# A change to a kernel

A Trainium2 kernel in raw Bass. Each change is traced through the code before it is run; then its result is given, and at the end why.

## The inputs

From the reference program:

~~~python
kernel_name = 'mk_gps_d2_gnn_r8_1b6e70'
~~~

The reference program's inputs, by name, type and shape:

~~~text
x: float32 [2500, 256]
src: int32 [42500]
dst: int32 [42500]
edge_type_8: int32 [42500]
L0_gnn_basis: float32 [4, 256, 256]
L0_gnn_comp: float32 [8, 4]
L0_gnn_loop_weight: float32 [256, 256]
L0_gnn_bias_param: float32 [256]
L0_mix_Wqkv: float32 [768, 256]
L0_mix_bqkv: float32 [768]
L0_mix_Wproj: float32 [256, 256]
L0_mix_bproj: float32 [256]
L0_mix_temperature: float32 [1, 8, 1, 1]
L0_ffn_gate_w: float32 [256, 8]
L0_ffn_gate_b: float32 [8]
L0_ffn_W1: float32 [8, 256, 512]
L0_ffn_b1: float32 [8, 512]
L0_ffn_W2: float32 [8, 512, 256]
L0_ffn_b2: float32 [8, 256]
L1_gnn_W: float32 [8, 256, 64]
L1_gnn_a: float32 [8, 128]
L1_gnn_Wo: float32 [512, 256]
L1_gnn_bo: float32 [256]
L1_mix_Wq: float32 [256, 256]
L1_mix_Wkv: float32 [512, 256]
L1_mix_Wproj: float32 [256, 256]
L1_mix_bproj: float32 [256]
L1_ffn_Wr: float32 [256, 8]
L1_ffn_br: float32 [8]
L1_ffn_W1: float32 [8, 256, 256]
L1_ffn_b1: float32 [8, 256]
L1_ffn_g1: float32 [8, 256]
L1_ffn_be1: float32 [8, 256]
L1_ffn_m1: float32 [8, 256]
L1_ffn_v1: float32 [8, 256]
L1_ffn_W2: float32 [8, 256, 256]
L1_ffn_b2: float32 [8, 256]
L1_ffn_g2: float32 [8, 256]
L1_ffn_be2: float32 [8, 256]
L1_ffn_m2: float32 [8, 256]
L1_ffn_v2: float32 [8, 256]
L1_ffn_Wo: float32 [8, 256, 256]
L1_ffn_bo: float32 [8, 256]
~~~

## The kernel

This version passes the check below. Parts that the changes do not touch are left out, as marked.

~~~python
from contextlib import ExitStack, contextmanager
import concourse.bass as bass
from concourse import mybir
F32 = mybir.dt.float32
F16 = mybir.dt.float16
I32 = mybir.dt.int32
ALU = mybir.AluOpType
ACT = mybir.ActivationFunctionType
AX = mybir.AxisListType.X
ds = bass.ds
P = 128
N = 2500
T = -(-N // P)
NP = T * P
LAST = N - (T - 1) * P
D = 256
K = D // P
E = 42500
# ... lines 19 to 24 left out
H = 8
DH = D // H
SUP = 2
UN = 6
NSUP = (E + T * (SUP * P - 1)) // (SUP * P)
NSUP = -(-NSUP // UN) * UN
NSLOT = NSUP * SUP
LN_EPS = 1e-5
QUAD = (DH // 2 + 1) * DH
FEAT = QUAD + DH + 1
FS = [(s * P, min(P, FEAT - s * P)) for s in range(-(-FEAT // P))]
GT = 4
NG = T // GT
class Link:
    def __init__(self, eng, sem):
        self.eng, self.sem, self.base, self.k = eng, sem, 0, 0
    def inc(self, ins):
        ins.then_inc(self.sem, 1)
        self.k += 1
# ... lines 44 to 47 left out
    def loop(self, n, per):
        start = self.base + self.k
        with self.eng.Fori(0, n) as i:
            self.base, self.k = start + i * per, 0
            yield i
            assert self.k == per, f"{self.k} steps in a round, not {per}"
        self.base, self.k = start + n * per, 0
def hold(eng, sem, value, held):
    eng.wait_ge(sem, value)
    eng.sem_inc(held, 1)
class Store:
    pass
def tensors(nc, ctx):
    def sb(name, shape, dt=F32):
        return ctx.enter_context(nc.sbuf_tensor(name, shape, dt))
    def ps(name, shape, dt=F32):
        return ctx.enter_context(nc.psum_tensor(name, shape, dt))
    sems = []
    def sem(name):
        sems.append(nc.alloc_semaphore(name))
        return sems[-1]
# ... lines 69 to 83 left out
    link(dve.scalar_tensor_tensor(out=s[:, :, 3], in0=s[:, :, 0], scalar=0.25, in1=s[:, :, 0], op0=ALU.mult, op1=ALU.mult))
# ... lines 85 to 87 left out
        sb, ps, sem = tensors(nc, ctx)
# ... lines 89 to 108 left out
        base = sb("base", [P, T])
# ... lines 110 to 117 left out
        consts = sem("consts")
        dv = sem("dv")
# ... lines 120 to 213 left out
def front0(nc, io, st):
    with ExitStack() as ctx:
        sb, ps, sem = tensors(nc, ctx)
# ... lines 217 to 247 left out
        dv = sem("dv1")
# ... lines 249 to 289 left out
        def _(dve):
# ... lines 291 to 353 left out
            scale = float(DH) ** 0.25
# ... lines 355 to 376 left out
        def _(act):
# ... lines 378 to 381 left out
            with act.Fori(0, T // 2) as i:
                for u in range(2):
                    t = 2 * i + u
                    act.wait_ge(transposed, t + 3)
                    nc.scalar.copy(xT[:, u], p_t[:, u, 0:D]).then_inc(xT_ready, 1)
                for u in range(2):
                    t = 2 * i + u
                    act.wait_ge(h_free, t + 1)
                    for q in range(4):
                        act.wait_ge(h_ready, 4 * t + q + 1)
                        nc.scalar.copy(h_out[:, u, q * 512:(q + 1) * 512], p_h[:, q % 2]).then_inc(h_copied, 1)
            act.wait_ge(ss_ready, 1)
            nc.scalar.activation(st.nrm[:, :], st.nrm[:, :], ACT.Sqrt).then_inc(nrm_ready, 1)
        @block.tensor
        def _(pe):
# ... lines 397 to 402 left out
            with pe.Fori(0, T // 2) as i:
# ... lines 404 to 410 left out
                for u in range(2):
# ... lines 412 to 425 left out
                    for j in range(CB):
                        for h in range(2):
                            last = pe.matmul(p_rec[:, h, 0:NSLOT], lo_rec[:, u, h, :, j], hi_hot[:, u, j],
                                             start=False, stop=False, skip_group_check=True)
                    last.then_inc(hot_used, 1)
# ... lines 431 to 650 stand in the diff
        w_p = sb("w_p0", [P, K, D])
        b_a = sb("b_a0", [P, D])
        b_b = sb("b_b0", [P, D])
        a = sb("a0", [P, 2, D])
        aT = sb("aT0", [P, 2, D])
# ... lines 656 to 658 left out
        dv = sem("dv3")
        a_ready = sem("a_ready0")
        held = sem("held0")
# ... lines 662 to 670 left out
            sp.dma_start(b_b[:, :], io["L0_gnn_bias_param"].partition_broadcast(P)).then_inc(w_in, 16)
        @block.gpsimd
        def _(pool):
            pool.sem_inc(a_ready, 2)
            with pool.Fori(0, T // 2) as i:
# ... lines 676 to 682 stand in the diff
            dve.wait_ge(w_in, 48)
            link(dve.tensor_tensor(b_a[:, :], b_a[:, :], b_b[:, :], ALU.add))
            x3 = st.x[:, :].rearrange("p (t d) -> p t d", t=T)
            link(dve.tensor_tensor(x3, x3, b_a[:, :].unsqueeze(1).broadcast_to([P, T, D]), ALU.add))
            dve.sem_inc(o_used, 2)
            with dve.Fori(0, T // 2) as i:
# ... lines 689 to 694 left out
        def _(act):
            act.sem_inc(aT_ready, 2)
            with act.Fori(0, T // 2) as i:
                for u in range(2):
# ... lines 699 to 701 left out
                    nc.scalar.copy(aT[:, u], p_t[:, u, 0:D]).then_inc(aT_ready, 1)
        @block.tensor
        def _(pe):
            pe.wait_ge(w_in, 48)
            pe.sem_inc(transposed, 2)
            with pe.Fori(0, T // 2) as i:
                for u in range(2):
                    t = 2 * i + u
                    pe.wait_ge(a_ready, t + 3)
# ... lines 711 to 722 left out
def normalise_and_route(nc, io, st, gate, bias, top2, tag):
    with ExitStack() as ctx:
        sb, ps, sem = tensors(nc, ctx)
# ... lines 726 to 737 left out
        sel = sb("sel" + tag, [P, 2, T, NE])
# ... lines 739 to 742 left out
        dv = sem("dv" + tag)
# ... lines 744 to 845 left out
HS = HID0 // P
BT = 4
# ... lines 848 to 852 left out
        sb, ps, sem = tensors(nc, ctx)
# ... lines 854 to 866 left out
        sel = sb("sel_m", [P, 2, T, NE])
# ... lines 868 to 881 left out
        base = sb("base_m", [P, NE])
# ... lines 883 to 893 left out
        after = sb("after_m", [1, NBM, NE])
# ... lines 895 to 901 left out
        dv = sem("dv_m")
        made = sem("made_m")
        consts = sem("consts_m")
# ... lines 905 to 914 left out
        sel_ready = sem("sel_ready_m")
# ... lines 916 to 1088 left out
def moe0(nc, io, st):
    RX = 6
    RY = 3
    with ExitStack() as ctx:
        sb, ps, sem = tensors(nc, ctx)
# ... lines 1094 to 1102 left out
        p_y = ps("p_yg", [P, 2, 512])
        gathered = [sem(f"gathered_x{r}") for r in range(RX)]
# ... lines 1105 to 1110 left out
        y_ready = sem("y_ready_g")
# ... lines 1112 to 1118 left out
            def gather(k):
                if k >= RX:
                    pool.wait_ge(x_turned, k - RX + 1)
                pool.indirect_dma_start(xg[:, k % RX], None, st.xn_table,
                                        bass.IndirectOffsetOnAxis(ap=st.from_tok[:, k:k + 1], axis=0)).then_inc(gathered[k % RX], 16)
# ... lines 1124 to 1148 left out
            def take_y(k):
                e = dve.value_load(st.block_e[0:1, k:k + 1], min_val=0, max_val=NE - 1)
                dve.wait_ge(y_ready, k + 1)
                if k >= RY:
                    dve.wait_ge(scattered, 16 * (k - RY + 1))
                dve.tensor_tensor(yb[:, k % RY], p_y[:, k % 2, 0:D], st.b2_all[:, ds(e * D, D)], ALU.add).then_inc(y_taken, 1)
                dve.wait_ge(y_taken, k + 1)
                dve.tensor_scalar(yo[:, k % RY], yb[:, k % RY], st.slot_w[:, k:k + 1], None, ALU.mult).then_inc(y_scaled, 1)
# ... lines 1157 to 1237 left out
        sb, ps, sem = tensors(nc, ctx)
# ... lines 1239 to 1265 left out
        p_kv = ps("p_kv1", [P, 512])
# ... lines 1267 to 1269 left out
        held = sem("held1")
        dv = sem("dv_front1")
# ... lines 1272 to 1469 left out
def segment_bound(nc, io, st):
    RING = 3
    with ExitStack() as ctx:
        sb, ps, sem = tensors(nc, ctx)
        rows = sb("rows_z", [P, RING, SUP, H])
        idx = sb("idx_z", [P, RING, SUP], I32)
        oh = sb("oh_z", [P, 2, SUP, P])
# ... lines 1477 to 1479 left out
        idx_ready = sem("idx_ready_z")
        held = sem("held_z")
        oh_ready = sem("oh_ready_z")
        agg_done = sem("agg_done_z")
        agg_added = sem("agg_added_z")
        gathered = [sem(f"gathered_z{r}") for r in range(RING)]
        dv = sem("dv_z")
# ... lines 1487 to 1503 left out
        def _(dve):
            link = Link(dve, dv)
            link(dve.memset(zsum[:, :], 0.0))
            def one_hot(s, u):
                dve.wait_ge(agg_done, s + 2)
                dve.tensor_tensor(oh[:, u], st.iota[:, :].unsqueeze(1).broadcast_to([P, SUP, P]),
                                  st.dloc[:, ds(s * SUP, SUP)].unsqueeze(2).broadcast_to([P, SUP, P]),
                                  ALU.is_equal).then_inc(oh_ready, 1)
            wide = dve.value_load(st.wide_flag[0:1, 0:1], min_val=0, max_val=1)
            with dve.If(wide > 0):
                dve.sem_inc(agg_added, 2)
                one_hot(0, 0)
                with dve.Fori(0, NSUP // UN) as i:
                    for c in range(UN):
# ... lines 1518 to 1520 left out
                        dve.wait_ge(agg_done, s + 4)
                        dve.wait_ge(agg_added, s + 2)
                        out = zsum[:, ds(tile * H, H)]
                        dve.tensor_tensor(out, out, p_z[:, c % 2, 0:H], ALU.add).then_inc(agg_added, 1)
                dve.wait_ge(agg_added, NSUP + 2)
# ... lines 1526 to 1542 left out
        def _(pe):
            wide = pe.value_load(st.wide_flag[0:1, 0:1], min_val=0, max_val=1)
            with pe.If(wide > 0):
                pe.sem_inc(agg_done, 3)
                with pe.Fori(0, NSUP // UN) as i:
                    for c in range(UN):
                        s, r = i * UN + c, c % RING
                        pe.wait_ge(oh_ready, s + 1)
                        pe.wait_ge(gathered[r], SUP * 16 * (2 * i + c // RING + 1))
                        pe.wait_ge(agg_added, s + 1)
# ... lines 1553 to 1562 stand in the diff
    EX = BATCH * 2 * H
    with ExitStack() as ctx:
        sb, ps, sem = tensors(nc, ctx)
        rows = sb("rows_g", [P, RING, BATCH, ROW1])
        oh = sb("oh_g", [P, RING, BATCH, P])
        ohT = sb("ohT_g", [P, 2, BATCH, P])
        node = sb("node_g", [P, 3, GR, 2 * H])
        score = sb("score_g", [P, 2, BATCH, H])
# ... lines 1571 to 1573 left out
        dv = sem("dv_g")
# ... lines 1575 to 1581 left out
        agg_done = sem("agg_done_g")
        agg_added = sem("agg_added_g")
        gathered = [sem(f"gathered_g{r}") for r in range(RING)]
        block = ctx.enter_context(nc.Block())
        @block.gpsimd
        def _(pool):
            for s in range(NBATCH):
                r = s % RING
                if s >= RING:
                    pool.wait_ge(agg_done, GR * (s - RING + 1))
                for j in range(BATCH):
                    at = s * BATCH + j
                    pool.indirect_dma_start(rows[:, r, j], None, st.g_table,
                                            bass.IndirectOffsetOnAxis(ap=st.row_src[:, at:at + 1], axis=0)).then_inc(gathered[r], 16)
        @block.vector
        def _(dve):
            link = Link(dve, dv)
            def one_hot(s):
                dve.tensor_tensor(oh[:, s % RING], st.iota[:, :].unsqueeze(1).broadcast_to([P, BATCH, P]),
                                  st.dloc[:, s * BATCH:(s + 1) * BATCH].unsqueeze(2).broadcast_to([P, BATCH, P]),
                                  ALU.is_equal).then_inc(oh_ready, 1)
            def tile_of(k):
                return dve.value_load(st.tile_of[0:1, k:k + 1], min_val=0, max_val=T - 1)
            def add_sum(k, tile):
                dve.wait_ge(agg_done, k + 1)
                if k:
                    dve.wait_ge(agg_added, k)
                out = st.acc[:, ds(tile * ROW1, ROW1)].rearrange("p (h c) -> p h c", h=2)
                dve.tensor_tensor(out, out, p_a[:, k % 2, :, 0:HALF], ALU.add).then_inc(agg_added, 1)
# ... lines 1611 to 1626 left out
            for s in range(NBATCH):
# ... lines 1628 to 1635 left out
                if GR == 2 and s >= 1:
                    tiles = [tile_of(GR * (s - 1) + g) for g in range(GR)]
# ... lines 1638 to 1644 left out
        def _(act):
            def turn(s):
# ... lines 1647 to 1704 left out
        sb, ps, sem = tensors(nc, ctx)
# ... lines 1706 to 1714 left out
        at = sb("at", [P, 2, D])
# ... lines 1716 to 1723 left out
        dv = sem("dvo")
# ... lines 1725 to 1760 left out
            def middle(t, u):
                dve.wait_ge(m_ready, t + 1)
                m = p_m[:, u, 0:2 * (P + 4)].rearrange("p (c n) -> p c n", c=2)
                d = d_m[:, u].rearrange("p (c g) -> p c g", c=2)
                link(dve.tensor_scalar(d, m[:, :, P:], 1e-6, None, ALU.max))
                link(dve.reciprocal(d_m[:, u], d_m[:, u]))
                dve.wait_ge(at_turned, t + 1)
                for c in range(2):
                    last = dve.tensor_tensor(at[:, u, c * P:(c + 1) * P].rearrange("p (g e) -> p g e", g=4),
                                             m[:, c, 0:P].rearrange("p (g e) -> p g e", g=4),
                                             d[:, c].unsqueeze(2).broadcast_to([P, 4, DH]), ALU.mult)
                last.then_inc(at_ready, 1)
# ... lines 1773 to 1857 left out
def ffn1(nc, io, st):
    with ExitStack() as ctx:
        sb, ps, sem = tensors(nc, ctx)
# ... lines 1861 to 1867 left out
        p_y = ps("p_yf", [P, 2, BT, D])
        b_in = sem("b_in_f")
        dv = sem("dv_ffn")
# ... lines 1871 to 1879 left out
        y_ready = sem("y_ready_f")
        y_used = sem("y_used_f")
# ... lines 1882 to 1967 left out
        def _(pe):
# ... lines 1969 to 1977 left out
            def first(n):
                e, at = n % NE, (n // NE) * BT * P
# ... lines 1980 to 1996 left out
            def bias(n):
# ... lines 1998 to 2000 left out
                for j in range(BT):
                    r, at = rows(n, j), ((n // NE) * BT + j) * P
# ... lines 2003 to 2024 left out
def finish(nc, io, st):
    with ExitStack() as ctx:
        _, _, sem = tensors(nc, ctx)
# ... lines 2028 to 2030 left out
        def _(sp):
            sp.dma_start(io["out"][0:(T - 1) * P, :].rearrange("(t p) d -> p t d", p=P),
                         st.x[:, 0:(T - 1) * D].rearrange("p (t d) -> p t d", d=D)).then_inc(x_out, 16)
            sp.dma_start(io["out"][(T - 1) * P:N, :], st.x[0:LAST, (T - 1) * D:T * D]).then_inc(x_out, 16)
            sp.wait_ge(x_out, 32)
def program(nc, io):
    with ExitStack() as ctx:
        st = Store()
        def sb(name, shape, dt=F32):
            return ctx.enter_context(nc.sbuf_tensor(name, shape, dt))
        st.x = sb("x", [P, T * D])
        st.ident = sb("ident", [P, P])
        st.iota = sb("iota", [P, P])
        st.rowmask = sb("rowmask", [P, 1])
        st.row_rel = sb("row_rel", [P, NSLOT], I32)
        st.row_src = sb("row_src", [P, NSLOT + 2 * SUP], I32)
        st.dloc = sb("dloc", [P, NSLOT + 2 * SUP])
        st.tile_of = sb("tile_of", [1, NSUP + 2], I32)
        st.h_table = nc.dram_tensor("h_table", (NP, R * D), F32).ap()
        st.h_rows = st.h_table.rearrange("n (r d) -> (n r) d", r=R)
        with ExitStack() as layer0:
            st.qk = layer0.enter_context(nc.sbuf_tensor("qk", [P, 2 * H * T * DH], F32))[:, :]
            st.v1 = layer0.enter_context(nc.sbuf_tensor("v1", [P, H * T * (DH + 1)], F32))[:, :]
            st.nrm = layer0.enter_context(nc.sbuf_tensor("nrm", [P, 2 * H * T], F32))
            with ExitStack() as edges:
                st.slot_hi = edges.enter_context(nc.sbuf_tensor("slot_hi", [EP, EC], F32))
                st.slot_lo = edges.enter_context(nc.sbuf_tensor("slot_lo", [EP, T, CW], F16))
                st.rec_hi = edges.enter_context(nc.sbuf_tensor("rec_hi", [EP, T, CW], F16))
                st.rec_lo = edges.enter_context(nc.sbuf_tensor("rec_lo", [EP, T, CW], F16))
                st.iota_s = edges.enter_context(nc.sbuf_tensor("iota_s", [P, NSLOT], F16))
# ... lines 2061 to 2067 stand in the diff
        st.xn_table = nc.dram_tensor("xn_table", (NP, D), F32).ap()
        st.x_acc = nc.dram_tensor("x_acc", (NP + P, D), F32).ap()
        with ExitStack() as moe:
            st.w1 = moe.enter_context(nc.sbuf_tensor("w1", [P, NE * K * HID0], F32))
            st.w2 = moe.enter_context(nc.sbuf_tensor("w2", [P, NE * HS * D], F32))
            st.b1_all = moe.enter_context(nc.sbuf_tensor("b1_all", [P, NE * HS], F32))
            st.b2_all = moe.enter_context(nc.sbuf_tensor("b2_all", [P, NE * D], F32))
# ... lines 2075 to 2081 left out
        st.cw = sb("cw", [P, T * NE])
        st.xnT = sb("xnT", [P, K, NP])
        st.g_table = nc.dram_tensor("g_table", (NP, ROW1), F32).ap()
        st.z_table = nc.dram_tensor("z_table", (NP, H), F32).ap()
        with ExitStack() as gat:
# ... lines 2087 to 2091 left out
            st.qT = gat.enter_context(nc.sbuf_tensor("qT", [P, T * D], F32))
# ... lines 2093 to 2097 left out
        st.ffn_w_in = ctx.enter_context(nc.semaphore("ffn_w_in"))
        st.f1 = sb("f1", [P, NE, K, D])
        st.f2 = sb("f2", [P, NE, K, D])
        st.f3 = sb("f3", [P, NE, K, D])
# ... lines 2102 to 2131 left out
~~~

## The check

Each version is built for the chip and then run in the instruction-level simulator with its race detector on. The run must end, and the outputs must be finite and agree with the reference within bounds. A version can fail by a data race, a semaphore race, a deadlock, NaN or inf, wrong values, a read of memory that it has not written, or a refusal by the build. The simulator fills memory that was never written with NaN and refuses most reads of bytes that still belong to an earlier tile.

## Change 1, to the kernel above

~~~diff
--- before.py
+++ after.py
@@ -431,220 +431,410 @@
             for h in range(2):
                 last = pe.matmul(p_rec[:, h, 0:NSLOT], zero[0:EP, :], st.iota_s[0:EP, :], start=False, stop=True, skip_group_check=True)
             last.then_inc(rec_ready, 1)
+BATCH = 4
+NBATCH = NSLOT // BATCH
+GR = BATCH // SUP
+assert NSLOT % BATCH == 0 and GR == 2
+PAIRS = H // 2
+HG = T // 2
+SHIFTS = DH // 2
+FQ = SHIFTS * DH
+FL = DH + DH // 2 + 1
+CH = FQ // P + 1
+BL = T // 4
 def mix0_and_gather(nc, io, st):
-    RING = 11
-    PER_HEAD = NSUP // H
-    PER_HEAD -= PER_HEAD % RING
-    TAIL = NSUP - H * PER_HEAD
-    AHEAD = 4
+    RING = 6
+    BF16 = mybir.dt.bfloat16
     with ExitStack() as ctx:
         sb, ps, sem = tensors(nc, ctx)
-        kq = sb("kq", [P, 2, T, 48])
-        feat = sb("feat", [P, 2, GT, FEAT])
-        fT = sb("fT", [P, 2, len(FS), P])
-        kvs = sb("kvs", [P, len(FS), DH + 1])
-        w_f = sb("w_f", [P, len(FS)])
-        r_y = sb("r_y", [P, GT])
-        rows = sb("rows", [P, RING, SUP, D])
-        idx = sb("idx", [P, RING, SUP], I32)
-        oh = sb("oh", [P, RING, SUP, P])
-        p_kv = ps("p_kv", [P, len(FS), DH + 1])
-        p_ta = ps("p_ta", [P, 2, 4, P])
-        p_tb = ps("p_tb", [P, 2, 512])
-        p_y = ps("p_y", [P, GT, DH + 1])
-        p_agg = ps("p_agg", [P, 2, 512])
+        rows = sb("rows", [P, RING, BATCH, D])
+        oh = sb("oh", [P, RING, BATCH, P])
+        kx = sb("kx", [P, 3, 2, 2, FL])
+        kf = sb("kf", [P, 3, 2, 2, FQ])
+        kvT = sb("kvT", [P, FQ + FL])
+        kvs = sb("kvs", [P, CH, P])
+        cst = sb("cst", [P, 1])
+        w_f = sb("w_f", [P, CH])
+        qn = sb("qn", [P, 2, 2, 4, DH])
+        q3 = sb("q3", [P, 2, 2, 4, 3, DH], BF16)
+        qT = sb("qT0", [P, 2, 2, 4 * P], BF16)
+        ident_b = sb("ident_b", [P, P], BF16)
+        turn_b = sb("turn_b", [3 * DH, 2 * DH], BF16)
+        sel = sb("sel", [3 * DH + 1, CH + 1, P], BF16)
+        a_sb = sb("a_sb", [P, 2, 2, 4 * P])
+        fT = sb("fT", [P, 3, 2, 4 * P])
+        ysb = sb("ysb", [P, 2, 4 * P])
+        r_y = sb("r_y", [P, 2, 4])
+        p_agg = ps("p_agg", [P, 4, D])
+        p_kv = ps("p_kv", [P, 2, 512])
+        p_sel = ps("p_sel", [P, 2, 512])
+        p_y = ps("p_y", [P, 512])
+        p_qT = ps("p_qT", [P, 2, 512], BF16)
         dv = sem("dv2")
+        consts = sem("consts2")
+        kn_ready = sem("kn_ready")
+        kx_ready = sem("kx_ready")
+        kf_ready = sem("kf_ready")
+        kf_used = sem("kf_used")
+        kvT_ready = sem("kvT_ready")
+        kv_turned = sem("kv_turned")
+        kvs_ready = sem("kvs_ready")
+        qn_ready = sem("qn_ready")
+        hi_ready = sem("hi_ready")
+        rest_ready = sem("rest_ready")
+        mid_ready = sem("mid_ready")
+        q3_ready = sem("q3_ready")
+        q_turned = sem("q_turned")
+        qT_ready = sem("qT_ready")
+        sel_ready = sem("sel_ready")
+        a_ready = sem("a_ready")
         f_ready = sem("f_ready")
-        f_used = sem("f_used")
-        kvs_ready = sem("kvs_ready")
-        t_ready = sem("t_ready")
-        fT_ready = sem("fT_ready")
-        y_ready = sem("y_ready")
+        y_done = sem("y_done")
+        y_copied = sem("y_copied")
+        y_turned = sem("y_turned")
         y_used = sem("y_used")
         oh_ready = sem("oh_ready")
-        idx_ready = sem("idx_ready")
-        held = sem("held")
         agg_done = sem("agg_done")
         agg_added = sem("agg_added")
         gathered = [sem(f"gathered{r}") for r in range(RING)]
         block = ctx.enter_context(nc.Block())
-        share = [PER_HEAD * (g + 1) // (2 * NG) - PER_HEAD * g // (2 * NG) for g in range(2 * NG)]
-        before = [sum(share[:g]) for g in range(2 * NG)]
+        p_kx = p_kv[:, 1, 64:64 + 2 * 4 * 48].rearrange("p (b i t c) -> p b i t c", b=2, i=2, t=2)
+        NB20 = PAIRS * BL
+        AT_KV = (1, 2, 4, 5, 7, 8, 9)
+        AT_Y = (0, 2, 4)
+        PER_PAIR = len(AT_KV) + BL * len(AT_Y)
+        assert PAIRS * PER_PAIR <= NBATCH
+        LEFT = range(PAIRS * PER_PAIR, NBATCH)
+        def kv_batch(p, m):
+            return p * PER_PAIR + AT_KV.index(m) if m in AT_KV else None
+        def y_batch(p, g, c):
+            return p * PER_PAIR + len(AT_KV) + g * len(AT_Y) + AT_Y.index(c) if c in AT_Y else None
         @block.gpsimd
         def _(pool):
-            def gather(s, r):
-                hold(pool, agg_done, s + 1, held)
-                pool.tensor_copy(idx[:, r], st.row_rel[:, ds(s * SUP, SUP)]).then_inc(idx_ready, 1)
-                hold(pool, idx_ready, s + 1, held)
-                for j in range(SUP):
+            for s in range(NBATCH):
+                r = s % RING
+                if s >= RING:
+                    pool.wait_ge(agg_done, GR * (s - RING + 1))
+                for j in range(BATCH):
+                    at = s * BATCH + j
                     pool.indirect_dma_start(rows[:, r, j], None, st.h_rows,
-                                            bass.IndirectOffsetOnAxis(ap=idx[:, r, j:j + 1], axis=0)
-                                            ).then_inc(gathered[r], 16)
-            with pool.Fori(0, H * PER_HEAD // RING) as i:
-                for r in range(RING):
-                    gather(i * RING + r, r)
-            for s in range(H * PER_HEAD, NSUP):
-                gather(s, s % RING)
+                                            bass.IndirectOffsetOnAxis(ap=st.row_rel[:, at:at + 1], axis=0)).then_inc(gathered[r], 16)
         @block.vector
         def _(dve):
             link = Link(dve, dv)
-            link.inc(dve.memset(feat[:, :, :, FEAT - 1:FEAT], 1.0))
+            q_h = st.qk[:, 0:H * T * DH].rearrange("p (h t e) -> p h t e", h=H, t=T)
+            k_h = st.qk[:, H * T * DH:].rearrange("p (h t e) -> p h t e", h=H, t=T)
+            nrm_q = st.nrm[:, 0:H * T].rearrange("p (h t) -> p h t", h=H)
+            nrm_k = st.nrm[:, H * T:].rearrange("p (h t) -> p h t", h=H)
             scale = float(DH) ** 0.25
             link(dve.memset(w_f[:, :], 1.0 / N))
-            link.inc(dve.memset(w_f[0:DH, 0:1], 0.5 / N))
-            link.inc(dve.memset(w_f[0:DH, 4:5], 0.5 / N))
-            link.inc(dve.memset(w_f[DH:2 * DH, 4:5], scale ** 2 / N))
-            link(dve.memset(w_f[2 * DH:2 * DH + 1, 4:5], scale ** 4 / N))
-            dve.sem_inc(agg_added, 2)
-            dve.sem_inc(y_used, 1)
-            qk_h = st.qk.rearrange("p (g t e) -> p (g t) e", g=2 * H, t=T)
-            nrm_h = st.nrm[:, :]
-            def one_hot(s, c):
-                dve.tensor_tensor(oh[:, c % RING], st.iota[:, :].unsqueeze(1).broadcast_to([P, SUP, P]),
-                                  st.dloc[:, ds(s * SUP, SUP)].unsqueeze(2).broadcast_to([P, SUP, P]),
+            link.inc(dve.memset(w_f[P - DH:, CH - 2:CH - 1], 0.5 / N))
+            link(dve.memset(w_f[0:DH, CH - 1:], scale ** 2 / N))
+            link.inc(dve.memset(kvs[:, CH - 1], 0.0))
+            link.inc(dve.memset(kvT[:, :], 0.0))
+            link.inc(dve.memset(kx[:, :, :, :, FL - 1:], 1.0))
+            link.inc(dve.memset(qT[3 * DH:3 * DH + 1, :, :, :], 1.0))
+            link.inc(dve.tensor_copy(ident_b[:, :], st.ident[:, :]))
+            link.inc(dve.memset(sel[:, :, :], 0.0))
+            for k in range(3):
+                part = slice(k * DH, (k + 1) * DH)
+                for c in range(2):
+                    link.inc(dve.tensor_copy(turn_b[part, c * DH:(c + 1) * DH], st.ident[part, part]))
+            dve.wait_ge(dv, link.base + link.k)
+            ext = turn_b[:, :]
+            a = ext.ap
+            shifted = bass.AP(ext.tensor, ext.offset + DH // 2 + 1, [a[0], [1, SHIFTS], [1, DH]])
+            link.inc(dve.tensor_copy(sel[0:3 * DH, 0].rearrange("p (j e) -> p j e", e=DH),
+                                     ext[:, 0:DH].unsqueeze(1).broadcast_to([3 * DH, P // DH, DH])))
+            link.inc(dve.tensor_copy(sel[0:3 * DH, 1:CH].rearrange("p c (j e) -> p (c j) e", e=DH), shifted))
+            link.inc(dve.tensor_copy(sel[0:3 * DH, CH, DH:DH + DH // 2], ext[:, DH // 2:DH]))
+            link(dve.memset(sel[3 * DH:, CH, 0:DH], 1.0))
+            dve.sem_inc(consts, 1)
+            def one_hot(s):
+                dve.tensor_tensor(oh[:, s % RING], st.iota[:, :].unsqueeze(1).broadcast_to([P, BATCH, P]),
+                                  st.dloc[:, s * BATCH:(s + 1) * BATCH].unsqueeze(2).broadcast_to([P, BATCH, P]),
                                   ALU.is_equal).then_inc(oh_ready, 1)
-            def add_sum(s, u, tile):
-                dve.wait_ge(agg_done, s + 1 + RING)
-                dve.wait_ge(agg_added, s + 2)
+            def tiles_of(s):
+                if not s:
+                    return None
+                return [dve.value_load(st.tile_of[0:1, k:k + 1], min_val=0, max_val=T - 1) for k in (GR * (s - 1), GR * (s - 1) + 1)]
+            def add_sum(k, tile):
+                dve.wait_ge(agg_done, k + 1)
+                if k:
+                    dve.wait_ge(agg_added, k)
                 out = st.x[:, ds(tile * D, D)]
-                dve.tensor_tensor(out, out, p_agg[:, u, 0:D], ALU.add).then_inc(agg_added, 1)
-            def products(b, which, g):
-                src = kq[:, which, g * GT:(g + 1) * GT]
-                a = src.ap
-                shifted = bass.AP(src.tensor, src.offset, [a[0], [48, GT], [1, DH // 2 + 1], [1, DH]])
-                out = feat[:, b, :, 0:QUAD].rearrange("p t (d e) -> p t d e", e=DH)
-                dve.tensor_tensor(out, src[:, :, 0:DH].unsqueeze(2).broadcast_to([P, GT, DH // 2 + 1, DH]), shifted,
-                                  ALU.mult).then_inc(f_ready, 1)
-                dve.tensor_copy(feat[:, b, :, QUAD:QUAD + DH], src[:, :, 0:DH]).then_inc(f_ready, 1)
-            def kq_head(which, h):
-                g0 = (1 - which) * H + h
-                link(dve.tensor_tensor(kq[:, which, :, 0:DH], qk_h[:, ds(g0 * T, T), :],
-                                       nrm_h[:, ds(g0 * T, T)].unsqueeze(2).broadcast_to([P, T, DH]), ALU.mult))
-                link(dve.tensor_copy(kq[:, which, :, DH:48], kq[:, which, :, 0:16]))
-            def supers(h, g):
-                for n in range(share[g]):
-                    c = before[g] + n
-                    s = h * PER_HEAD + c
-                    tile = dve.value_load(st.tile_of[0:1, ds(s, 1)], min_val=0, max_val=T - 1)
-                    one_hot(s + AHEAD, c + AHEAD)
-                    add_sum(s, c % 2, tile)
-            kq_head(0, 0)
-            for c in range(AHEAD):
-                one_hot(c, c)
-            dve.wait_ge(f_used, 1)
-            products(0, 0, 0)
-            with link.loop(H, 4 + 1 + NG) as h:
-                for g in range(2 * NG):
-                    if g == NG - 2:
-                        kq_head(1, h)
-                    if g == 2 * NG - 2:
-                        kq_head(0, (h + 1) % H)
-                    dve.wait_ge(f_used, 2 * NG * h + g + 2)
-                    n = (g + 1) % (2 * NG)
-                    products(n % 2, n // NG, n % NG)
-                    if g:
-                        supers(h, g - 1)
-                    if g >= NG:
-                        y = g - NG
-                        dve.wait_ge(y_ready, 2 + GT * (NG * h + y) + GT)
-                        link(dve.reciprocal(r_y[:, :], p_y[:, :, DH]))
-                        dve.tensor_tensor(st.mix[:, :].rearrange("p (t c) -> p t c", t=T)[:, y * GT:(y + 1) * GT, ds(h * DH, DH)],
-                                          p_y[:, :, 0:DH], r_y[:, :].unsqueeze(2).broadcast_to([P, GT, DH]),
-                                          ALU.mult).then_inc(y_used, 1)
-                    if g == 2 * NG - 1:
-                        supers(h, g)
-                    if g == NG - 1:
-                        dve.wait_ge(f_used, 2 * NG * h + NG + 2)
-                        dve.tensor_tensor(kvs[:, 0:4], p_kv[:, 0:4], w_f[:, 0:4].unsqueeze(2).broadcast_to([P, 4, DH + 1]),
-                                          ALU.mult).then_inc(kvs_ready, 1)
-                        m = FS[4][1]
-                        link(dve.tensor_scalar(kvs[0:m, 4], p_kv[0:m, 4], w_f[0:m, 4:5], None, ALU.mult))
-                        dve.sem_inc(kvs_ready, 1)
-            for c in range(TAIL):
-                s = H * PER_HEAD + c
-                tile = dve.value_load(st.tile_of[0:1, s:s + 1], min_val=0, max_val=T - 1)
-                if s + AHEAD < NSUP:
-                    one_hot(s + AHEAD, c + AHEAD)
-                add_sum(s, c % 2, tile)
+                dve.tensor_tensor(out, out, p_agg[:, k % 4], ALU.add).then_inc(agg_added, 1)
+            def sums(s, tiles):
+                if s:
+                    for g in range(GR):
+                        add_sum(GR * (s - 1) + g, tiles[g])
+                if s + 3 < NBATCH:
+                    one_hot(s + 3)
+            def keys(n):
+                p, m = n // HG, n % HG
+                if n >= 3:
+                    dve.wait_ge(kf_used, n - 2)
+                h, t = slice(2 * p, 2 * p + 2), slice(2 * m, 2 * m + 2)
+                dve.tensor_tensor(kx[:, n % 3, :, :, 0:DH], k_h[:, h, t], nrm_k[:, h, t].unsqueeze(3).broadcast_to([P, 2, 2, DH]),
+                                  ALU.mult).then_inc(kn_ready, 1)
+            def key_features(n):
+                dve.wait_ge(kx_ready, 2 * (n + 1))
+                if n >= 3:
+                    dve.wait_ge(kf_used, n - 2)
+                dve.wait_ge(kn_ready, n + 1)
+                pair = kx[:, n % 3].rearrange("p i t c -> p (i t) c")
+                mate = p_kx[:, n % 2].rearrange("p i t c -> p (i t) c")
+                b = mate.ap
+                shifts = bass.AP(mate.tensor, mate.offset + 1, [b[0], [48, 4], [1, SHIFTS], [1, DH]])
+                dve.tensor_tensor(kf[:, n % 3].rearrange("p i t (j e) -> p (i t) j e", e=DH),
+                                  pair[:, :, 0:DH].unsqueeze(2).broadcast_to([P, 4, SHIFTS, DH]), shifts, ALU.mult).then_inc(kf_ready, 1)
+                dve.tensor_tensor(pair[:, :, DH:DH + DH // 2], pair[:, :, 0:DH // 2], mate[:, :, 0:DH // 2],
+                                  ALU.mult).then_inc(kf_ready, 1)
+            def fold(p):
+                dve.wait_ge(kv_turned, p + 1)
+                if p:
+                    dve.wait_ge(y_done, CH * BL * p)
+                dve.tensor_tensor(kvs[:, 0:CH - 1], p_y[:, :].rearrange("p (c n) -> p c n", n=P),
+                                  w_f[:, 0:CH - 1].unsqueeze(2).broadcast_to([P, CH - 1, P]), ALU.mult).then_inc(kvs_ready, 1)
+                m = FL - 1
+                dve.tensor_scalar(kvs[0:m, CH - 1], p_kv[0:m, 0, 0:P], w_f[0:m, CH - 1:CH], None, ALU.mult).then_inc(kvs_ready, 1)
+                if p:
+                    dve.wait_ge(y_copied, BL * p)
+                dve.tensor_scalar(cst[:, :], kvT[:, FQ + FL - 1:], scale ** 4 / N, None, ALU.mult).then_inc(kvs_ready, 1)
+            def part_of(q):
+                return slice(2 * (q // BL), 2 * (q // BL) + 2), slice(4 * (q % BL), 4 * (q % BL) + 4)
+            def query(q):
+                h, t = part_of(q)
+                if q >= 2:
+                    dve.wait_ge(q3_ready, q - 1)
+                dve.tensor_tensor(qn[:, q % 2], q_h[:, h, t], nrm_q[:, h, t].unsqueeze(3).broadcast_to([P, 2, 4, DH]),
+                                  ALU.mult).then_inc(qn_ready, 1)
+            def query_rest(q):
+                dve.wait_ge(hi_ready, q + 1)
+                dve.wait_ge(qn_ready, q + 1)
+                dve.tensor_tensor(qn[:, q % 2], qn[:, q % 2], q3[:, q % 2, :, :, 0], ALU.subtract).then_inc(rest_ready, 1)
+            def query_low(q):
+                dve.wait_ge(mid_ready, q + 1)
+                dve.wait_ge(rest_ready, q + 1)
+                dve.tensor_tensor(q3[:, q % 2, :, :, 2], qn[:, q % 2], q3[:, q % 2, :, :, 1], ALU.subtract).then_inc(q3_ready, 1)
+            def query_features(q, c, i):
+                n = CH * q + c
+                dve.wait_ge(sel_ready, 12 * q + 2 + 2 * c + i + 1)
+                dve.wait_ge(a_ready, 2 * q + i + 1)
+                if n >= 3:
+                    dve.wait_ge(y_done, n - 2)
+                dve.tensor_tensor(fT[:, n % 3, i], a_sb[:, q % 2, i], p_sel[:, i], ALU.mult).then_inc(f_ready, 1)
+            def divide(q):
+                h, t = part_of(q)
+                dve.wait_ge(y_turned, q + 1)
+                dve.wait_ge(qn_ready, q + 1)
+                y = p_kv[:, 0].rearrange("p (t i e) -> p i t e", t=4, i=2)
+                if q:
+                    dve.wait_ge(y_used, q)
+                link(dve.reciprocal(r_y[:, :, :], y[:, :, :, DH]))
+                dve.tensor_tensor(q_h[:, h, t], y[:, :, :, 0:DH], r_y[:, :, :].unsqueeze(3).broadcast_to([P, 2, 4, DH]),
+                                  ALU.mult).then_inc(y_used, 1)
+            query(0)
+            for s in range(3):
+                one_hot(s)
+            query_rest(0)
+            query_low(0)
+            for p in range(PAIRS):
+                keys(HG * p)
+                if p:
+                    divide(BL * p - 1)
+                for m in range(HG):
+                    s = kv_batch(p, m)
+                    tiles = None if s is None else tiles_of(s)
+                    if m + 1 < HG:
+                        keys(HG * p + m + 1)
+                    key_features(HG * p + m)
+                    if s is not None:
+                        sums(s, tiles)
+                fold(p)
+                for g in range(BL):
+                    q = BL * p + g
+                    for c in range(CH):
+                        s = y_batch(p, g, c)
+                        tiles = None if s is None else tiles_of(s)
+                        for i in range(2):
+                            query_features(q, c, i)
+                        if q + 1 < NB20:
+                            if c == 0:
+                                query(q + 1)
+                            if c == 1:
+                                query_rest(q + 1)
+                            if c == 2:
+                                query_low(q + 1)
+                        if c == 2 and g:
+                            divide(q - 1)
+                        if s is not None:
+                            sums(s, tiles)
+            divide(NB20 - 1)
+            for s in LEFT:
+                sums(s, tiles_of(s))
+            for g, tile in enumerate(tiles_of(NBATCH)):
+                add_sum(GR * (NBATCH - 1) + g, tile)
         @block.scalar
         def _(act):
-            act.sem_inc(fT_ready, 2)
-            with act.Fori(0, H) as h:
-                for g in range(NG):
-                    for j in range(GT):
-                        n = GT * NG * h + GT * g + j
-                        act.wait_ge(t_ready, n + 1)
-                        act.wait_ge(y_ready, n + 1)
-                        nc.scalar.copy(fT[:, j % 2, 0:4], p_ta[:, j % 2])
-                        m = FS[4][1]
-                        nc.scalar.copy(fT[0:m, j % 2, 4], p_tb[0:m, j % 2, 0:P]).then_inc(fT_ready, 1)
+            def spread_keys(n):
+                act.wait_ge(kn_ready, n + 1)
+                if n >= 2:
+                    act.wait_ge(kf_ready, 2 * (n - 1))
+                src = kx[:, n % 3].rearrange("p i t c -> p (i t) c")
+                out = p_kx[:, n % 2].rearrange("p i t c -> p (i t) c")
+                nc.scalar.copy(out[:, :, 0:DH // 2], src[:, :, DH // 2:DH]).then_inc(kx_ready, 1)
+                nc.scalar.copy(out[:, :, DH // 2:], src[:, :, 0:DH]).then_inc(kx_ready, 1)
+            def take_kv(p):
+                act.wait_ge(kf_used, HG * (p + 1))
+                if p:
+                    act.wait_ge(kvs_ready, 3 * p)
+                for i in range(2):
+                    r = slice(64 * i, 64 * i + DH + 1)
+                    nc.scalar.copy(kvT[r, 0:FQ], p_kv[r, 0]).then_inc(kvT_ready, 1)
+                    nc.scalar.copy(kvT[r, FQ:], p_kv[r, 1, 0:FL]).then_inc(kvT_ready, 1)
+            def high(q):
+                act.wait_ge(qn_ready, q + 1)
+                nc.scalar.copy(q3[:, q % 2, :, :, 0], qn[:, q % 2]).then_inc(hi_ready, 1)
+            def middle(q):
+                act.wait_ge(rest_ready, q + 1)
+                nc.scalar.copy(q3[:, q % 2, :, :, 1], qn[:, q % 2]).then_inc(mid_ready, 1)
+            def take_q(q):
+                act.wait_ge(q_turned, q + 1)
+                nc.scalar.copy(qT[0:3 * DH, q % 2], p_qT[0:3 * DH]).then_inc(qT_ready, 1)
+            def take_a(q, i):
+                act.wait_ge(sel_ready, 12 * q + i + 1)
+                if q >= 2:
+                    act.wait_ge(f_ready, 2 * CH * (q - 1))
+                nc.scalar.copy(a_sb[:, q % 2, i], p_sel[:, i]).then_inc(a_ready, 1)
+            def take_y(q):
+                act.wait_ge(y_done, CH * (q + 1))
+                act.wait_ge(kvs_ready, 3 * (q // BL + 1))
+                if q >= 2:
+                    act.wait_ge(y_turned, q - 1)
+                nc.scalar.activation(ysb[:, q % 2], p_y[:, :], ACT.Identity, bias=cst[:, 0:1]).then_inc(y_copied, 1)
+            act.wait_ge(consts, 1)
+            high(0)
+            middle(0)
+            take_q(0)
+            for p in range(PAIRS):
+                for m in range(HG):
+                    spread_keys(HG * p + m)
+                take_kv(p)
+                for g in range(BL):
+                    q = BL * p + g
+                    take_a(q, 0)
+                    take_a(q, 1)
+                    if g:
+                        take_y(q - 1)
+                    if q + 1 < NB20:
+                        high(q + 1)
+                        middle(q + 1)
+                        take_q(q + 1)
+                take_y(BL * p + BL - 1)
         @block.tensor
         def _(pe):
-            pe.sem_inc(f_used, 2)
-            pe.sem_inc(y_ready, 2)
-            pe.sem_inc(agg_done, RING)
-            def sums(s, c):
+            def sums(s):
+                r = s % RING
                 pe.wait_ge(oh_ready, s + 1)
-                pe.wait_ge(gathered[c % RING], SUP * 16 * ((s - c % RING) // RING + 1) if isinstance(s, int) else SUP * 16 * ring_turn(s, c))
-                pe.wait_ge(agg_added, s + 1)
-                for j in range(SUP):
-                    last = pe.matmul(p_agg[:, c % 2, 0:D], oh[:, c % RING, j], rows[:, c % RING, j], start=j == 0, stop=j == SUP - 1)
-                last.then_inc(agg_done, 1)
-            turn = {}
-            def ring_turn(s, c):
-                return turn["h"] * (PER_HEAD // RING) + c // RING + 1
-            def supers(h, g):
-                turn["h"] = h
-                for n in range(share[g]):
-                    c = before[g] + n
-                    sums(h * PER_HEAD + c, c)
-            with pe.Fori(0, H) as h:
-                for g in range(NG):
-                    pe.wait_ge(f_ready, 2 * (2 * NG * h + g + 1))
-                    b = g % 2
-                    for j in range(GT):
-                        v = st.v1[:, ds(h * (T * (DH + 1)) + (g * GT + j) * (DH + 1), DH + 1)]
-                        for n, (f, m) in enumerate(FS):
-                            last = pe.matmul(p_kv[0:m, n], feat[:, b, j, f:f + m], v, start=g == 0 and j == 0 and n == 0,
-                                             stop=g == NG - 1 and j == GT - 1 and n == len(FS) - 1, skip_group_check=True)
-                    last.then_inc(f_used, 1)
-                    if g + 1 < NG:
-                        supers(h, g)
-                def turn_tile(g, j):
-                    b = (NG + g) % 2
-                    pe.wait_ge(fT_ready, GT * (NG * h + g) + j + 1)
-                    for n in range(4):
-                        pe.transpose(p_ta[:, j % 2, n], feat[:, b, j, n * P:(n + 1) * P], st.ident[:, :])
-                    f, m = FS[4]
-                    pe.transpose(p_tb[0:m, j % 2, 0:P], feat[:, b, j, f:f + m], st.ident[:, :]).then_inc(t_ready, 1)
-                def y_tile(g, j):
-                    pe.wait_ge(fT_ready, GT * (NG * h + g) + j + 3)
-                    if j == 0:
-                        pe.wait_ge(y_used, NG * h + g + 1)
-                        if g == 0:
-                            pe.wait_ge(kvs_ready, 2 * (h + 1))
-                    for n, (f, m) in enumerate(FS):
-                        last = pe.matmul(p_y[:, j], fT[0:m, j % 2, n], kvs[0:m, n], start=n == 0, stop=n == len(FS) - 1)
-                    last.then_inc(y_ready, 1)
-                def turn_first_tiles(g):
-                    pe.wait_ge(f_ready, 2 * (2 * NG * h + NG + g + 1))
-                    turn_tile(g, 0)
-                    turn_tile(g, 1)
-                turn_first_tiles(0)
-                supers(h, NG - 1)
-                for g in range(NG):
-                    y_tile(g, 0)
-                    turn_tile(g, 2)
-                    y_tile(g, 1)
-                    turn_tile(g, 3)
-                    pe.drain().then_inc(f_used, 1)
-                    y_tile(g, 2)
-                    y_tile(g, 3)
-                    if g + 1 < NG:
-                        turn_first_tiles(g + 1)
-                    supers(h, NG + g)
-            for c in range(TAIL):
-                sums(H * PER_HEAD + c, c)
+                pe.wait_ge(gathered[r], 16 * BATCH * (s // RING + 1))
+                for j in range(BATCH):
+                    k = GR * s + j // SUP
+                    if j % SUP == 0 and k >= 4:
+                        pe.wait_ge(agg_added, k - 3)
+                    last = pe.matmul(p_agg[:, k % 4], oh[:, r, j], rows[:, r, j], start=j % SUP == 0, stop=j % SUP == SUP - 1)
+                    if j % SUP == SUP - 1:
+                        last.then_inc(agg_done, 1)
+            def gather_kv(n):
+                p, m = n // HG, n % HG
+                pe.wait_ge(kf_ready, 2 * (n + 1))
+                if m == 0 and p:
+                    pe.wait_ge(y_used, BL * p)
+                for t in range(2):
+                    for part in range(2):
+                        for i in range(2):
+                            h = 2 * p + i
+                            v = st.v1[:, (h * T + 2 * m + t) * (DH + 1):(h * T + 2 * m + t + 1) * (DH + 1)]
+                            r = slice(64 * i, 64 * i + DH + 1)
+                            out, f = ((p_kv[r, 0], kf[:, n % 3, i, t]), (p_kv[r, 1, 0:FL], kx[:, n % 3, i, t]))[part]
+                            last = pe.matmul(out, v, f, start=m == 0 and t == 0, stop=m == HG - 1 and t == 1, skip_group_check=True)
+                last.then_inc(kf_used, 1)
+            def turn_kv(p):
+                pe.wait_ge(kvT_ready, 4 * (p + 1))
+                if p:
+                    pe.wait_ge(y_copied, BL * p)
+                for c in range(CH - 1):
+                    pe.transpose(p_y[:, c * P:(c + 1) * P], kvT[:, c * P:(c + 1) * P], st.ident[:, :])
+                pe.transpose(p_kv[0:FL, 0, 0:P], kvT[:, FQ:], st.ident[:, :]).then_inc(kv_turned, 1)
+            def turn_q(q):
+                pe.wait_ge(q3_ready, q + 1)
+                pe.wait_ge(mid_ready, q + 1)
+                if q:
+                    pe.wait_ge(qT_ready, q)
+                for i in range(2):
+                    for t in range(4):
+                        last = pe.transpose(p_qT[0:3 * DH, i, t * P:(t + 1) * P], q3[:, q % 2, i, t].rearrange("p k e -> p (k e)"),
+                                            ident_b[:, :])
+                last.then_inc(q_turned, 1)
+            def choose(q, c, i):
+                n = 12 * q + 2 * c + i
+                if c == 0:
+                    pe.wait_ge(qT_ready, q + 1)
+                    if q:
+                        pe.wait_ge(f_ready, 2 * CH * (q - 1) + 2 * (CH - 1) + i + 1)
+                elif c == 1:
+                    pe.wait_ge(a_ready, 2 * q + i + 1)
+                else:
+                    pe.wait_ge(f_ready, 2 * CH * q + 2 * (c - 2) + i + 1)
+                pe.matmul(p_sel[:, i], sel[:, c], qT[0:3 * DH + 1, q % 2, i], start=True, stop=True).then_inc(sel_ready, 1)
+            def apply(q, c):
+                n = CH * q + c
+                pe.wait_ge(f_ready, 2 * (n + 1))
+                if c == 0:
+                    if q:
+                        pe.wait_ge(y_copied, q)
+                    pe.wait_ge(kvs_ready, 3 * (q // BL + 1))
+                for i in range(2):
+                    last = pe.matmul(p_y[64 * i:64 * i + 64], kvs[:, c, 64 * i:64 * i + 64], fT[:, n % 3, i],
+                                     start=c == 0, stop=c == CH - 1, skip_group_check=True)
+                last.then_inc(y_done, 1)
+            def turn_y(q):
+                pe.wait_ge(y_copied, q + 1)
+                if q:
+                    pe.wait_ge(y_used, q)
+                for t in range(4):
+                    last = pe.transpose(p_kv[:, 0, t * P:(t + 1) * P], ysb[:, q % 2, t * P:(t + 1) * P], st.ident[:, :])
+                last.then_inc(y_turned, 1)
+            pe.wait_ge(consts, 1)
+            turn_q(0)
+            for p in range(PAIRS):
+                if p:
+                    turn_y(BL * p - 1)
+                for m in range(HG):
+                    gather_kv(HG * p + m)
+                    if m in AT_KV:
+                        sums(kv_batch(p, m))
+                for g in range(BL):
+                    q = BL * p + g
+                    for i in range(2):
+                        choose(q, 0, i)
+                    if g == 0:
+                        turn_kv(p)
+                    for c in range(CH):
+                        for i in range(2):
+                            choose(q, c + 1, i)
+                        if c == 1 and g:
+                            turn_y(q - 1)
+                        if c == 3 and q + 1 < NB20:
+                            turn_q(q + 1)
+                        if c:
+                            apply(q, c - 1)
+                        if c in AT_Y:
+                            sums(y_batch(p, g, c))
+                    apply(q, CH - 1)
+            turn_y(NB20 - 1)
+            for s in LEFT:
+                sums(s)
 def out0(nc, io, st):
     with ExitStack() as ctx:
         sb, ps, sem = tensors(nc, ctx)
@@ -676,7 +866,8 @@
                 for u in range(2):
                     t = 2 * i + u
                     hold(pool, transposed, t + 1, held)
-                    pool.tensor_copy(a[:, u], st.mix[:, ds(t * D, D)]).then_inc(a_ready, 1)
+                    pool.tensor_copy(a[:, u].rearrange("p (h o e) -> p h o e", h=H, o=1),
+                                     st.qk[:, 0:H * T * DH].rearrange("p (h t e) -> p h t e", h=H, t=T)[:, :, ds(t, 1)]).then_inc(a_ready, 1)
         @block.vector
         def _(dve):
             link = Link(dve, dv)
@@ -1553,10 +1744,6 @@
                         for j in range(SUP):
                             last = pe.matmul(p_z[:, c % 2, 0:H], oh[:, c % 2, j], rows[:, r, j], start=j == 0, stop=j == SUP - 1)
                         last.then_inc(agg_done, 1)
-BATCH = 4
-NBATCH = NSLOT // BATCH
-GR = BATCH // SUP
-assert NSLOT % BATCH == 0
 def attend(nc, io, st):
     RING = 6
     HALF = ROW1 // 2
@@ -2061,7 +2248,6 @@
                 st.iota_h = edges.enter_context(nc.sbuf_tensor("iota_h", [EP, P, CW], F16))
                 slot_edges(nc, io, st)
                 front0(nc, io, st)
-            st.mix = layer0.enter_context(nc.sbuf_tensor("mix", [P, T * D], F32))
             mix0_and_gather(nc, io, st)
             out0(nc, io, st)
         st.moe_w_in = ctx.enter_context(nc.semaphore("moe_w_in"))
~~~

### Trace

1. Hunks in order.
- Constants `BATCH`, `NBATCH`, `GR`, `HG`, `BL`, `FL`, `FQ`, `CH` move up or are new.
- `mix0_and_gather` is rewritten. It has new SBUF tiles and PSUM `p_agg [P,4,D]`, `p_kv [P,2,512]` with the view `p_kx`, `p_sel`, `p_y` and bf16 `p_qT`. About 25 semaphores replace the old ones, and the gathers index `st.row_rel` directly.
- `out0` reads the mixed result from `st.qk` instead of `st.mix`.
- The old constants before `attend` go away.
- `st.mix` is no longer allocated.

2. Sizes. T=20 and NSUP=186, so NSLOT=372 and NBATCH=93. PER_PAIR = 7+5*3 = 22, and 4*22=88 ≤ 93, so LEFT is 88..92. FQ=512, FL=49, CH=5. PSUM takes p_agg 2 banks, p_kv 2, p_sel 2, p_y 1, p_qT 1: eight exactly. The new SBUF tiles total about 104 KiB. With x 20 KiB, qk 40 KiB, v1 about 20.6 KiB and the small tables, that stays clear of the limit.

3. Are the new features the same polynomial? `mate` holds k16..31 and then k0..31, so `mate[1+j+e]` is k[(17+j+e)%32]. `shifted` starts at column 17 of a doubled identity and selects the same index of q; its highest column is 17+15+31=63, inside 64. Shift 0 is j=15, rows 96..127 of chunk 3, where `w_f[P - DH:, CH - 2:CH - 1]` is 0.5/N. Shift 16 appears once through `pair[:, :, DH:DH + DH // 2]`. The linear rows get scale²/N and the constant enters as `cst`. The algebra agrees.

4. Unwritten bytes? `kvT`, `sel` and `kvs[:, CH - 1]` are zeroed, row 96 of `qT` and column 48 of `kx` are set to one, and `consts` gates PE and ACT. `p_sel` covers all 128 rows, because zero columns of `sel` yield zeros. `turn_b` is filled on three 32-row blocks. Every read has a writer.

5. Gather ring. For s=6 Pool waits agg_done ≥ 2, so batch 0 is consumed. PE waits `16 * BATCH * (s // RING + 1)`: 64 for s=0..5, 128 for s=6, 1024 for s=92. `one_hot(s + 3)` follows `add_sum(2s-1)`, which needs agg_done 2s, so batch s-3 has left the slot. PE takes slot k%4 after agg_added k-3. Slot bytes are ordered.

6. Query ring. `query(q)` waits q3_ready q-1. `take_q(q)` on ACT precedes `high(q+2)`, so q3 is free by then. `choose(q,c,i)` for c≥2 waits for f_ready 2CHq+2(c-2)+i+1, the feature step that read the previous `p_sel[:, i]`; c=1 waits a_ready. `fT` is reused after y_done n-2. At q=1 `take_y(0)` needs y_done 5, issued before `choose(1,0)`. At the last q=19, the final `take_y`, `turn_y` and `divide` close the counts. No cycle appears: hi, rest, mid and low alternate between DVE and ACT, and PE asks for `turn_q(q+1)` only at c=3.

7. Pair turnover. For p=1, `gather_kv(10)` waits y_used 5 before writing p_kv bank 0, and `turn_kv` waits y_copied 5 before writing p_y. `fold` waits y_done 25 and y_copied 5. `take_kv` waits kvs_ready 3. All close.

8. Do the engines stay apart by bank in `p_kv`? The view is `p_kx = p_kv[:, 1, 64:64 + 2 * 4 * 48]`, floats 64..447 of bank 1. PE accumulates values at `p_kv[r, 1, 0:FL]`, floats 0..48 of the same bank, on partitions 0..32 and 64..96. The bytes are disjoint. The Trainium skill's PSUM page says any two engines on one bank and quadrant at the same time collide, even at disjoint columns, and that the hardware does not arbitrate.

9. What orders them? ACT `spread_keys(n)` waits kn_ready n+1 and kf_ready 2(n-1). PE `gather_kv(n-2)` waits kf_ready 2(n-1). With n=2 both wait kf_ready 2: ACT then writes `p_kx[:, 0]` while PE writes `p_kv[r, 1, 0:FL]`, and neither waits on the other. kn_ready 3 comes from `keys(2)`, issued by DVE after key_features(0); gather_kv(0) has eight matmuls, four of them 512 wide, so it may still run then. kf_used does not gate this: `keys` waits kf_used n-2 only from n=3.

10. The DVE side of the same bank. `key_features(n)` waits `kx_ready, 2 * (n + 1)` and reads `p_kx[:, n%2]`. `spread_keys(n+1)` needs kn_ready n+2 and kf_ready 2n, both met before key_features(n) starts, since `keys(n+1)` precedes it on DVE. For n=1, once `keys(2)` is done ACT writes half 0 while DVE reads half 1 of bank 1. Nothing orders the two, and their start conditions coincide. This recurs on every middle trip, for example n=5, and up to n=8 of a pair. It is a bank overlap by construction.

11. The same question for `p_agg [P, 4, D]`: 1 KiB per slot, so k=0 and k=1 share a bank. `add_sum(2s)` needs only agg_done 2s+1, while PE may still be writing k=2s+1 there. For s=0 nothing orders that pair either, though DVE usually reaches the sum later. The replaced layout was `[P, 2, 512]`, one bank per slot.

12. `out0`: `a[:, u]` viewed as (h, 1, e) matches `st.qk` at tile t with shape [P,8,1,32]. `divide(19)` has written q_h inside the earlier block. Legal for Pool, since both are SBUF.

13. Operand rules. The bf16 transposes write an even-length contiguous bf16 output. DVE takes one PSUM input in `key_features` and in `query_features`. Starts at partitions 0, 64 and 96 are quadrant starts. In p_kv each head owns its own two quadrants, so `start` does not clear the other head's bits.

14. Weighing. Arithmetic, counts and space hold as printed. The standing fault is the sharing of PSUM bank 1 of `p_kv` by ACT writes, DVE reads and PE writes with no semaphore among them, met in the first pair. `p_agg` is a second, less certain case. The forecast is a race in the form of a PSUM bank conflict; the doubt is whether the check counts disjoint bytes in one bank.

Verdict before the run: it fails with a data race (chance of passing: 42 in 100).

### Result

The version failed with a data race.

~~~text
PsumBankConflict: PSUM bank conflict (core 0): DVE READ(p_kv) and the earlier Activation WRITE(p_kv) both use PSUM bank 3, partitions 0-31, and nothing orders them: the earlier instruction is Activation instruction #109 and engine DVE is only synchronized with Activation instructions through #107.
Prior Instruction I-7177 : ACT TensorCopy out=[dt.float32@p_kv_set+784:[[1024, 128], [48, 4], [1, 32]]] in=[dt.float32@kx_set+196:[[588, 128], [49, 4], [1, 32]]]  update:S[kx_ready]++1
Current Instruction I-2370 : DVE TensorTensor wait:S[kn_ready]>=1 out=[dt.float32@kf_set:[[6144, 128], [1, 2048]]] in=[dt.float32@kx_set:[[588, 128], [49, 4], [0, 16], [1, 32]], dt.float32@p_kv_set+577:[[1024, 128], [48, 4], [1, 16], [1, 32]]] op=AluOpType.mult  update:S[kf_ready]++1
~~~

## Trying a fix

Step 10: Activation #109 writes `p_kv_set+784`, the second copy of `spread_keys(1)`; DVE reads `+577` in `key_features(0)`, knowing only #107. Both use bank 3. `p_sel`, idle then, gives each half its own bank and covers step 9; step 11's `p_agg` slots get waits per bank.

~~~diff
--- before.py
+++ after.py
@@ -499,5 +499,5 @@
         gathered = [sem(f"gathered{r}") for r in range(RING)]
         block = ctx.enter_context(nc.Block())
-        p_kx = p_kv[:, 1, 64:64 + 2 * 4 * 48].rearrange("p (b i t c) -> p b i t c", b=2, i=2, t=2)
+        p_kx = p_sel[:, :, 0:4 * 48].rearrange("p b (i t c) -> p b i t c", i=2, t=2)
         NB20 = PAIRS * BL
         AT_KV = (1, 2, 4, 5, 7, 8, 9)
@@ -560,5 +560,5 @@
                 return [dve.value_load(st.tile_of[0:1, k:k + 1], min_val=0, max_val=T - 1) for k in (GR * (s - 1), GR * (s - 1) + 1)]
             def add_sum(k, tile):
-                dve.wait_ge(agg_done, k + 1)
+                dve.wait_ge(agg_done, GR * (k // GR + 1))
                 if k:
                     dve.wait_ge(agg_added, k)
@@ -741,6 +741,6 @@
                 for j in range(BATCH):
                     k = GR * s + j // SUP
-                    if j % SUP == 0 and k >= 4:
-                        pe.wait_ge(agg_added, k - 3)
+                    if j == 0 and k >= 4:
+                        pe.wait_ge(agg_added, k - 2)
                     last = pe.matmul(p_agg[:, k % 4], oh[:, r, j], rows[:, r, j], start=j % SUP == 0, stop=j % SUP == SUP - 1)
                     if j % SUP == SUP - 1:
~~~

`kf_ready` orders reuse of each `p_sel` half. `kn_ready` puts a new pair's spreading after the last `query_features`, and PE passes the last `kf_ready` wait before `choose`. For `p_agg`, batch s waits for 2s-2 sums and its first sum waits for 2s+2 `agg_done`; the odd slots already needed both counts, so no cycle is added. PSUM stays at eight banks. A second hidden conflict, or an error in the new arithmetic, remains the doubt. Chance of passing: 80 in 100.

The patched version passed the check.

The pass confirms that the reported pair no longer conflicts once each half of `p_kx` has its own bank of `p_sel`: the two instructions are still unordered, but they no longer share a bank. The patched version was not run on a chip. The patch cures that fault. The two `p_agg` hunks were not tested alone, so the run does not prove them separately. They give up the overlap of a batch's first sum with its second slot's matmuls, and of a batch's second sum with the first matmuls of the batch that reuses its bank. The change's purpose is kept.

## Why change 1 failed

The deciding rule, from both the message and the Trainium skill's PSUM page, is that two engines in one bank and quadrant need an order, even for disjoint bytes. Before the change `kq_head` took the shifted copy inside DVE's own SBUF tile `kq`, so the keys never passed through PSUM, and `p_agg` had one bank per slot.

A chip would be harmed when the accesses overlap: that page measures ScalarE write against VectorE read as `PSUM_COLLISION`, status 1004, with mostly wrong reads. This kernel on a chip is not run.

The trace in hindsight. The forecast was right. Step 10 decided it: its worked trip was n=1; the reported pair is n=0, which its general condition covers.

False: step 2, "about 104 KiB"; the printed new SBUF tiles sum to 104,364 bytes, about 102 KiB, without effect. Also false: step 14's "no semaphore among them"; `kx_ready` and `kf_ready` do link ACT with DVE, and `kf_ready` and `kf_used` link DVE with PE, but they order the reuse of one half and not the two halves of the bank.

The result settles step 14's doubt: disjoint bytes in one bank do count. Step 9's PE-against-ACT overlap and step 11's `p_agg` overlap are unordered in the code but not named by the message. The patched version has neither: `p_kx` no longer shares a bank with the PE sums, and `p_agg` keeps two slots per bank, but PE and DVE now hand over a whole bank at a time.

To carry over. When a change packs both halves of a double buffer, or another engine's accumulator, into one PSUM bank, check order between the engines per bank and quadrant as well as per byte: a wait that orders the reuse of one half does not order an access to the other half.
